# A change to a kernel

A Trainium2 kernel in raw Bass. Each change is traced through the code before it is run; then its result is given, and at the end why.

## The inputs

The reference program's inputs, by name, type and shape:

~~~text
L0_attn_x: float32 [16, 256, 128]
L0_attn_A_log: float32 [128, 16]
L0_attn_D_param: float32 [128]
L0_attn_W_bc: float32 [128, 32]
L0_attn_W_dt: float32 [128, 64]
L0_attn_W_dtproj: float32 [64, 128]
L0_attn_b_dtproj: float32 [128]
L0_ffn_gate_w: float32 [8, 128]
L0_ffn_w1: float32 [8, 128, 512]
L0_ffn_b1: float32 [8, 512]
L0_ffn_w2: float32 [8, 512, 128]
L0_ffn_b2: float32 [8, 128]
L1_attn_W_Q: float32 [128, 128]
L1_attn_W_K: float32 [128, 128]
L1_attn_W_V: float32 [128, 128]
L1_ffn_gamma: float32 [128]
L1_ffn_beta: float32 [128]
L1_ffn_Wg: float32 [8, 128]
L1_ffn_bg: float32 [8]
L1_ffn_W1: float32 [8, 512, 128]
L1_ffn_b1: float32 [8, 512]
L1_ffn_W2: float32 [8, 128, 512]
L1_ffn_b2: float32 [8, 128]
~~~

## The kernel

This version passes the check below. Parts that the changes do not touch are left out, as marked.

~~~python
from contextlib import ExitStack, contextmanager
import concourse.bass as bass
from concourse import mybir
ALU = mybir.AluOpType
ACT = mybir.ActivationFunctionType
AX_X = mybir.AxisListType.X
F32, F16, BF16 = mybir.dt.float32, mybir.dt.float16, mybir.dt.bfloat16
I32, U32 = mybir.dt.int32, mybir.dt.uint32
P = 128
SEQ, SLEN, D = 16, 256, 128
NTOK = SEQ * SLEN
TILES = NTOK // P
GROUPS = 8
TG = TILES // GROUPS
GC = TG * P
NS = 16
RANK = 64
NE = 8
HID = 512
HC = HID // P
HEADS, HD = 16, 8
LN_EPS = 1e-5
TOP_EPS = (1e-9, 1e-8)
BLOCKS = 72
FIRST = 2
BPG = BLOCKS // (GROUPS - FIRST)
ROWF = 2 * D + 2
STEPS = 16
BACK = 4
XR = 6
assert BLOCKS >= 2 * TILES + NE - 1 and BPG % XR == 0 and BPG + 4 <= STEPS
class Steps:
    def __init__(self, eng, sem):
        self.eng, self.sem, self.n, self.off = eng, sem, 0, 0
    def done(self, ins):
        ins.then_inc(self.sem, 1)
        self.n += 1
    def wait(self):
        self.eng.wait_ge(self.sem, self.off + self.n)
    def seq(self, ins):
        self.done(ins)
        self.wait()
    @contextmanager
    def loop(self, first, end, per):
        n0 = self.n
        with self.eng.Fori(first, end) as i:
            self.off = (i - first) * per
            yield i
        assert self.n == n0 + per, (self.n - n0, per)
        self.n, self.off = n0 + per * (end - first), 0
def hold_of(eng, held):
    return lambda: eng.sem_inc(held, 1)
def build(nc, a, out):
    ctx = ExitStack()
    with ctx:
        def sb(name, shape, dt=F32):
            return ctx.enter_context(nc.sbuf_tensor(name, shape, dt))
        def ps(name, shape, dt=F32):
            return ctx.enter_context(nc.psum_tensor(name, shape, dt))
        def sem(name):
            return ctx.enter_context(nc.semaphore(name))
        def dram(name, shape, dt):
            return nc.dram_tensor(name, shape, dt, kind="Internal").ap()
        slots_dram = [dram(f"slots{l}", [BLOCKS * P, ROWF], F16) for l in range(2)]
        NRES = 2 * NTOK
        res_dram = [dram(f"results{l}", [NRES, D], F32) for l in range(2)]
        x = sb("x", [P, TILES, D])
        xT = sb("xT", [P, NTOK])
        big = sb("big", [P, NTOK])
        parts = sb("parts", [P, NTOK], BF16)
        rows = sb("rows", [P, TILES, ROWF], F16)
        decay = sb("decay", [P, NS, GC])
        work = sb("work", [P, 8, GC])
        w1h = sb("w1h", [P, 2 * NE * HID], F16)
        w1l = sb("w1l", [P, 2 * NE * HID], F16)
        w2h = sb("w2h", [P, 2 * NE * HID], F16)
        w2l = sb("w2l", [P, 2 * NE * HID], F16)
        xrow = sb("xrow", [P, XR, ROWF], F16)
        xrT = sb("xrT", [P, 2, 2 * D], F16)
        hid = sb("hid", [P, 2, HID])
        hid_h = sb("hid_h", [P, 2, HID], F16)
        hid_l = sb("hid_l", [P, 2, HID], F16)
        res = sb("res", [P, XR, D])
        b1 = sb("b1", [P, 2 * NE * HC])
        idf = sb("idf", [P, P])
        idh = sb("idh", [P, P], F16)
        upper = sb("upper", [P, P], BF16)
        ones = sb("ones", [P, P], BF16)
        pick = sb("pick", [96, 2 * NS], BF16)
        wbc = sb("wbc", [P, 96])
        wdt = sb("wdt", [P, RANK])
        wdp = sb("wdp", [RANK, D])
        gate = sb("gate", [P, 2, NE])
        cols = sb("cols", [P, 2 + NS])
        avec = sb("avec", [P, NS])
        bgate = sb("bgate", [P, NE])
        stats = sb("stats", [P, TILES, 6])
        mean = sb("mean", [P, TILES])
        vare = sb("vare", [P, TILES])
        rstd = sb("rstd", [P, TILES])
        ntmp = sb("ntmp", [P, TILES])
        logits = sb("logits", [P, TILES, NE])
        mask = sb("mask", [P, TILES * NE], BF16)
        count_i = sb("count_i", [P, BLOCKS], I32)
        count = sb("count", [P, BLOCKS])
        topw = sb("topw", [P, 2, TILES])
        slot = sb("slot", [P, 2, TILES], I32)
        eid = sb("eid", [1, BLOCKS], I32)
        pb = ps("pb", [P, 4, GC])
        py = ps("py", [P, GC])
        px = ps("px", [P, 2 * D], F16)
        ph = ps("ph", [P, HID])
        po = ps("po", [P, GC])
        s_x = sem("s_x")
# ... lines 115 to 128 left out
        s_ones = sem("s_ones")
        s_held = [sem(f"s_held{i}") for i in range(3)]
        s_aexp = sem("s_aexp")
        s_avec = sem("s_avec")
        s_whi, s_wlo = sem("s_whi"), sem("s_wlo")
        s_var, s_rstd = sem("s_var"), sem("s_rstd")
        s_xn = sem("s_xn")
        s_xnT = sem("s_xnT")
        s_xT = sem("s_xT")
        s_lg = sem("s_lg")
        s_bc, s_parts = sem("s_bc"), sem("s_parts")
        s_low, s_lowout = sem("s_low"), sem("s_lowout")
        s_pre = sem("s_pre")
        s_soft = sem("s_soft")
        s_delta = sem("s_delta")
        s_rhi = sem("s_rhi")
        s_rlo = sem("s_rlo")
        s_mask, s_rank = sem("s_mask"), sem("s_rank")
        s_expin, s_expout = sem("s_expin"), sem("s_expout")
        s_topw = sem("s_topw")
        s_slot = sem("s_slot")
        s_bb, s_cb = sem("s_bb"), sem("s_cb")
        s_bx = sem("s_bx")
        s_a = sem("s_a")
        s_scan = sem("s_scan")
        s_prod = sem("s_prod")
        s_ysum = sem("s_ysum")
        s_yT, s_yTT = sem("s_yT"), sem("s_yTT")
        s_att = sem("s_att")
        s_xr, s_xrout = sem("s_xr"), sem("s_xrout")
        s_l1, s_gelu, s_hl = sem("s_l1"), sem("s_gelu"), sem("s_hl")
        s_l2, s_res = sem("s_l2"), sem("s_res")
        s_x1 = sem("s_x1")
        s_add = sem("s_add")
        s_norm = sem("s_norm")
        s_xf, s_gb = sem("s_xf"), sem("s_gb")
        s_xg = sem("s_xg")
        s_qkv, s_v = sem("s_qkv"), sem("s_v")
        s_qks, s_qke = sem("s_qks"), sem("s_qke")
        s_tran = sem("s_tran")
        s_p1, s_tsum = sem("s_p1"), sem("s_tsum")
        block = ctx.enter_context(nc.Block())
        decay_all = decay[:, :, :].rearrange("p a c -> p (a c)")
        stage = decay_all.rearrange("p (s c) -> p s c", s=8)
        rows_id = rows[:, :, :].rearrange("p t c -> p (t c)").bitcast(I32).rearrange(
            "p (t c) -> p t c", t=TILES)[:, :, D]
        b2 = rows[:, :, :].rearrange("p t c -> p (t c)").bitcast(F32)[:, 0:NE * D]
        parts_f = parts[:, :].bitcast(F32)
        wqkv = parts_f[:, 0:3 * D]
        gb = parts_f[:, 3 * D:5 * D].rearrange("p (k d) -> p k d", k=2)
        fill = xrow[:, 0, :]
        tmp_a = hid_h[:, :, :].rearrange("p r c -> p (r c)").bitcast(F32)
        tmp_b = hid_l[:, :, :].rearrange("p r c -> p (r c)").bitcast(F32)
        yT = work[:, 7, :]
        xTg = work[:, 6, :]
        fill_id = fill[:, :].bitcast(I32)[:, D:D + 1]
        work_all = work[:, :, :].rearrange("p a c -> p (a c)")
        xn = work_all.rearrange("p (t c) -> p t c", c=D)
        x_all = x[:, :, :].rearrange("p t c -> p (t c)")
        xf = big[:, :].rearrange("p (t c) -> p t c", t=TILES)
        logits_all = logits[:, :, :].rearrange("p t k -> p (t k)")
        low = res[:, :, :].rearrange("p r c -> p (r c)")[0:RANK, 0:GC]
        product = decay_all.rearrange("p (k t c) -> p k t c", k=2, t=TG)
        SMALL = 13
        def ids_of(r):
            return xrow[:, r, :].bitcast(I32)[:, D:D + 1]
        def group(g):
            return bass.ds(g * GC, GC)
        def tile(g, t):
            return bass.ds(g * GC + t * P, P)
        def col(i):
            return bass.ds(i, 1)
        def blockno(l, g, j):
            return (g - FIRST) * BPG + (j + l * BLOCKS)
        def turn(l, g, j):
            return (g - FIRST) * (BPG // XR) + (j // XR + l * (BLOCKS // XR))
        def turned(par):
            return ph[:, :] if par else py[:, :]
        def xfT(par):
            return tmp_b[:, :] if par else tmp_a[:, :]
        def hidden(l, j):
            return py if l == 1 and j % 2 else ph
        def expert(e, g, j):
            return e.value_load(eid[0:1, col((g - FIRST) * BPG + j)], min_val=0, max_val=NE - 1)
        @block.sync
        def _(e):
            e.dma_start(x[:, :, :], a["x"].rearrange("(t p) d -> p t d", p=P)).then_inc(s_x, 16)
            small = [(wbc[:, 32 * q:32 * q + 32], a["W_bc"]) for q in range(3)]
            small += [(wdt[:, :], a["W_dt"]), (wdp[:, :], a["W_dtproj"]), (gate[:, 0, :], a["gate_0"]),
                      (gate[:, 1, :], a["gate_1"]), (cols[:, 0:1], a["b_dt"]),
                      (cols[:, 1:2], a["D_param"]), (cols[:, 2:2 + NS], a["A_log"]),
                      (b1[:, 0:NE * HC], a["b1_0"]), (b1[:, NE * HC:2 * NE * HC], a["b1_1"]),
                      (bgate[:, :], a["bg"].to_broadcast([P, NE]))]
            assert len(small) == SMALL
            for dst, src in small:
                e.dma_start(dst, src).then_inc(s_small, 16)
            for i in range(2 * NE):
                l, n = i // NE, i % NE
                if i >= 8:
                    e.wait_ge(s_wlo, i - 7)
                e.dma_start(stage[:, i % 8, 0:HID], a[f"w1_{l}"][n]).then_inc(s_stage[i % 8], 16)
                e.dma_start(stage[:, i % 8, HID:2 * HID], a[f"w2_{l}"][n]).then_inc(s_stage[i % 8], 16)
            e.wait_ge(s_const, 1)
            for l in range(2):
                e.dma_start(slots_dram[l].rearrange("(b p) c -> p b c", p=P),
                            fill[:, :].unsqueeze(1).to_broadcast([P, BLOCKS, ROWF])).then_inc(s_zeroed[l], 16)
            for l in range(2):
                e.wait_ge(s_disp[l], 16 * 2 * TILES)
                e.dma_start(b2, a[f"b2_{l}"].to_broadcast([P, NE * D])).then_inc(s_b2, 16)
                def block_rows(g, j, used):
                    if used:
                        e.wait_ge(s_sent[j % XR], turn(l, g, j) * 16)
                    e.dma_start(xrow[:, j % XR, :], slots_dram[l][bass.ds(blockno(0, g, j) * P, P), :])\
                        .then_inc(s_row[j % XR], 16)
                for j in range(BPG):
                    block_rows(FIRST, j, l * BPG + j >= XR)
                with e.Fori(FIRST + 1, GROUPS) as g:
                    for j in range(BPG):
                        block_rows(g, j, True)
                for r in range(XR):
                    e.wait_ge(s_sent[r], 16 * (l + 1) * (BLOCKS // XR))
                e.wait_ge(s_att, (l + 1) * GROUPS + 1)
                if l == 0:
                    for dst, src in ((wqkv, a["wqkv"]), (gb[:, 0, :], a["gamma"].to_broadcast([P, D])),
                                     (gb[:, 1, :], a["beta"].to_broadcast([P, D]))):
                        e.dma_start(dst, src).then_inc(s_late, 16)
                with e.Fori(0, GROUPS // BACK) as turn_:
                    for q in range(BACK):
                        g = turn_ * BACK + q
                        e.wait_ge(s_x1, g + (1 + l * GROUPS))
                        for k in range(2):
                            e.dma_start(decay[:, 2 * q + k, :].rearrange("p (t c) -> p t c", t=TG),
                                        res_dram[l][bass.ds(g * GC + k * NTOK, GC), :].rearrange(
                                            "(t p) c -> p t c", p=P)).then_inc(s_back[q], 16)
        @block.gpsimd
        def _(e):
# ... lines 265 to 284 left out
            def rows_low(l, g):
                hi, lo = (rows[:, bass.ds(g * TG, TG), k * D:(k + 1) * D] for k in range(2))
                e.tensor_tensor(lo, (xf if l else xn)[:, bass.ds(g * TG, TG), :], hi, ALU.subtract).then_inc(s_rlo, 1)
            for i in range(2 * NE):
                if i % 2 == 0:
                    e.wait_ge(s_rhi, i // 2 + 1)
                    rows_low(0, i // 2)
                e.wait_ge(s_whi, i + 1)
                sl = slice(i * HID, (i + 1) * HID)
                e.tensor_tensor(w1l[:, sl], stage[:, i % 8, 0:HID], w1h[:, sl], ALU.subtract)
                e.tensor_tensor(w2l[:, sl], stage[:, i % 8, HID:2 * HID], w2h[:, sl], ALU.subtract).then_inc(s_wlo, 1)
            for l in range(2):
                if l == 1:
                    with e.Fori(0, GROUPS) as g:
                        e.wait_ge(s_xn, g + (GROUPS + 1))
                        hold()
                        e.tensor_tensor(x_all[:, group(g)], x_all[:, group(g)], work_all[:, group(g)],
                                        ALU.add).then_inc(s_add, 1)
                    with e.Fori(0, GROUPS) as g:
                        e.wait_ge(s_rhi, g + (GROUPS + 1))
                        hold()
# ... lines 306 to 310 left out
                for k in range(2):
# ... lines 312 to 314 left out
                    if k == 0:
                        e.wait_ge(s_disp[l], 16 * TILES)
                        st.seq(e.iota(rows_id, pattern=[[P, TILES]], base=NTOK, channel_multiplier=1))
                with e.Fori(FIRST, GROUPS) as g:
                    for j in range(BPG):
                        e.wait_ge(s_res, blockno(l, g, j) + 2)
                        hold()
                        e.indirect_dma_start(res_dram[l], bass.IndirectOffsetOnAxis(ids_of(j % XR), 0),
# ... lines 323 to 325 left out
        def _(e):
            st = Steps(e, s_act)
            hold = hold_of(e, s_held[1])
            for free in (s_xrout, s_gelu, s_v):
                e.sem_inc(free, 1)
            e.wait_ge(s_small, 16 * SMALL)
            e.activation(avec[:, :], cols[:, 2:2 + NS], ACT.Exp).then_inc(s_aexp, 1)
            def rstd_of(n):
                e.wait_ge(s_var, n)
                st.seq(e.activation(ntmp[:, :], vare[:, :], ACT.Ln))
                e.activation(rstd[:, :], ntmp[:, :], ACT.Exp, scale=-0.5).then_inc(s_rstd, 1)
            def gate_exp(n):
                e.wait_ge(s_expin, n)
                e.activation(logits_all, logits_all, ACT.Exp).then_inc(s_expout, 1)
            rstd_of(1)
            def channels_out(g):
                e.wait_ge(s_xnT, g + 1)
                e.copy(xT[:, group(g)], py[:, :]).then_inc(s_xT, 1)
            def rows_high(l, g):
                hi = rows[:, bass.ds(g * TG, TG), 0:D]
                if l == 0:
                    e.wait_ge(s_xn, g + 1)
                    e.copy(hi, xn[:, bass.ds(g * TG, TG), :]).then_inc(s_rhi, 1)
                else:
                    e.wait_ge(s_gb, g + 1)
                    hold()
                    e.copy(hi, xf[:, bass.ds(g * TG, TG), :]).then_inc(s_rhi, 1)
            def low_out(g):
                e.wait_ge(s_low, g + 1)
                if g > 0:
                    e.wait_ge(s_pre, g)
                e.copy(low, pb[0:RANK, 3, :]).then_inc(s_lowout, 1)
            def softplus(g):
                e.wait_ge(s_pre, g + 1)
                st.seq(e.activation(tmp_a[:, :], ph[:, :], ACT.Abs, bias=cols[:, 0:1]))
                st.seq(e.activation(tmp_a[:, :], tmp_a[:, :], ACT.Exp, scale=-1.0))
                e.wait_ge(s_delta, g + 1)
                e.activation(tmp_b[:, :], tmp_a[:, :], ACT.Ln, bias=1.0).then_inc(s_soft, 1)
            def weights_high(i):
                e.wait_ge(s_stage[i % 8], 32 * (i // 8 + 1))
                sl = slice(i * HID, (i + 1) * HID)
                e.copy(w1h[:, sl], stage[:, i % 8, 0:HID])
                e.copy(w2h[:, sl], stage[:, i % 8, HID:2 * HID]).then_inc(s_whi, 1)
            channels_out(0)
            for g in range(GROUPS):
                rows_high(0, g)
                low_out(g)
                weights_high(2 * g)
                if g + 1 < GROUPS:
                    channels_out(g + 1)
                softplus(g)
                weights_high(2 * g + 1)
            gate_exp(1)
            def decay_of(g, n):
                e.wait_ge(s_scan, g * NS + (n + 1))
                hold()
                e.activation(decay[:, n, :], big[:, group(g)], ACT.Exp, scale=avec[:, n:n + 1]).then_inc(s_a, 1)
            def block_in(l, g, j):
                e.wait_ge(s_xr, blockno(l, g, j) + 1)
                e.copy(xrT[:, j % 2, :], px[:, :]).then_inc(s_xrout, 1)
            def block_gelu(l, g, j):
                en = expert(e, g, j)
                e.wait_ge(s_hl, blockno(l, g, j) + 1)
                e.wait_ge(s_l1, blockno(l, g, j) + 1)
                hold()
                for c in range(HC):
                    ins = e.activation(hid[:, j % 2, c * P:(c + 1) * P], hidden(l, j)[:, c * P:(c + 1) * P], ACT.Gelu,
                                       bias=b1[:, col(en * HC + (l * NE * HC + c))])
                ins.then_inc(s_gelu, 1)
            def blocks_at(l, g, i):
                if i < BPG:
                    block_in(l, g, i)
                if 1 <= i < 1 + BPG:
                    block_gelu(l, g, i - 1)
            def scan_group(g, with_blocks, last=False):
                if with_blocks:
                    for i in range(BPG + 1):
                        blocks_at(0, g, i)
                if not last:
                    for n in range(NS):
                        decay_of(g + 1, n)
            e.wait_ge(s_wlo, 2 * NE)
            e.wait_ge(s_avec, 1)
            for n in range(NS):
                decay_of(0, n)
            with e.Fori(0, FIRST) as g:
                scan_group(g, False)
            with e.Fori(FIRST, GROUPS - 1) as g:
                scan_group(g, True)
            scan_group(GROUPS - 1, True, last=True)
            rstd_of(2)
            def normalise(g):
                for t in range(TG):
                    ins = e.activation(work_all[:, tile(g, t)], x_all[:, tile(g, t)], ACT.Identity,
                                       bias=ntmp[:, col(g * TG + t)], scale=rstd[:, col(g * TG + t)])
                ins.then_inc(s_xn, 1)
            e.wait_ge(s_norm, 1)
            normalise(0)
            normalise(1)
            with e.Fori(0, GROUPS // 2 - 1) as pair:
                for par in range(2):
                    g = pair * 2 + par
                    e.wait_ge(s_xnT, g + (GROUPS + 1))
                    hold()
                    e.copy(xT[:, group(g)], turned(par)).then_inc(s_xT, 1)
                    normalise(g + 2)
            for g in range(GROUPS - 2, GROUPS):
                e.wait_ge(s_xnT, g + (GROUPS + 1))
                e.copy(xT[:, group(g)], turned(g % 2)).then_inc(s_xT, 1)
            rstd_of(3)
            with e.Fori(0, GROUPS // 2) as pair:
                for par in range(2):
                    g = pair * 2 + par
                    rows_high(1, g)
                    e.wait_ge(s_xnT, g + (2 * GROUPS + 1))
                    e.wait_ge(s_lg, g + (GROUPS - 1))
                    e.copy(xfT(par), turned(par)).then_inc(s_xT, 1)
            gate_exp(2)
            def head_input(g):
                e.wait_ge(s_qkv, g + 1)
                hold()
                e.copy(xTg, xT[:, group(g)]).then_inc(s_xg, 1)
            def v_out(g):
                e.wait_ge(s_qkv, g + 2)
                e.copy(work[:, 2, :].rearrange("p (t c) -> p t c", t=TG), pb[:, :, 2 * D:3 * D]).then_inc(s_v, 1)
            def head_exps(g):
                for k in range(2):
                    e.wait_ge(s_qks, g * 2 + (k + 2))
                    e.activation(work[:, k, :], work[:, k, :], ACT.Exp).then_inc(s_qke, 1)
            def head_group(g, with_blocks, last=False):
                for i in range(STEPS):
                    if with_blocks:
                        blocks_at(1, g, i)
                    if i == 0:
                        head_exps(g)
                    if i == 8 and not last:
                        head_input(g + 1)
                    if i == 13 and not last:
                        v_out(g + 1)
            e.wait_ge(s_topw, 2)
            head_input(0)
            v_out(0)
            with e.Fori(0, FIRST) as g:
                head_group(g, False)
            with e.Fori(FIRST, GROUPS - 1) as g:
                head_group(g, True)
            head_group(GROUPS - 1, True, last=True)
            with e.Fori(0, GROUPS) as g:
                e.wait_ge(s_x1, g + (GROUPS + BACK + 1))
                e.dma_start(out[bass.ds(g * GC, GC), :].rearrange("(t p) d -> p t d", p=P),
                            x[:, bass.ds(g * TG, TG), :]).then_inc(s_out, 16)
            e.wait_ge(s_out, 16 * GROUPS)
        @block.tensor
        def _(e):
            e.sem_inc(s_qkv, 1)
            e.wait_ge(s_const, 1)
            e.wait_ge(s_small, 16 * SMALL)
            def to_channels(src, g, dst=py):
                for t in range(TG):
                    ins = e.transpose(dst[:, t * P:(t + 1) * P], src[:, tile(g, t)], idf[:, :])
                ins.then_inc(s_xnT, 1)
            def gate_logits(l, g, src):
                for t in range(TG):
                    at = (g * TG + t) * NE
                    ins = e.matmul(po[:, at:at + NE], src[:, tile(g, t)] if l == 0 else
                                   src[:, t * P:(t + 1) * P], gate[:, l, :], start=True, stop=True)
                ins.then_inc(s_lg, 1)
            def ranks(l):
                e.wait_ge(s_mask, l + 1)
                e.matmul(pb[:, 0, 0:TILES * NE], upper[:, :], mask[:, :], start=True, stop=True)
                e.matmul(pb[:, 1, 0:TILES * NE], ones[:, :], mask[:, :], start=True, stop=True).then_inc(s_rank, 1)
            e.wait_ge(s_xn, 1)
            to_channels(work_all, 0)
            for g in range(GROUPS):
                e.wait_ge(s_xT, g + 1)
                if g > 0:
                    e.wait_ge(s_lowout, g)
                e.matmul(pb[0:RANK, 3, :], wdt[:, :], xT[:, group(g)], start=True, stop=True).then_inc(s_low, 1)
                if g > 0:
                    e.wait_ge(s_parts, g)
                e.matmul(pb[0:96, 2, :], wbc[:, :], xT[:, group(g)], start=True, stop=True).then_inc(s_bc, 1)
                gate_logits(0, g, xT)
                if g + 1 < GROUPS:
                    e.wait_ge(s_xn, g + 2)
                    to_channels(work_all, g + 1)
                e.wait_ge(s_lowout, g + 1)
                e.wait_ge(s_delta, g + 1)
# ... lines 513 to 515 left out
            def spread(g, n, bank, ready, c):
                e.matmul(pb[:, bank, :], pick[:, c + n:c + n + 1].to_broadcast([96, P]), parts[0:96, group(g)],
                         start=True, stop=True).then_inc(ready, 1)
            def b_row(g, n):
                if 2 <= n < 4:
                    e.wait_ge(s_bx, g * NS + (n - 1))
                spread(g, n, n % 2, s_bb, 0)
            def c_row(g, n):
                if n >= 2:
                    e.wait_ge(s_prod, g * NS + (n - 1))
                spread(g, n, 2 + n % 2, s_cb, NS)
            def y_sum(g, n):
                if n >= NS - 2:
                    e.wait_ge(s_prod, g * NS + (n + 1))
                if n == 0:
                    e.wait_ge(s_att, g + 1)
                e.matmul(py[:, :], idf[:, :], work[:, 4 + n % 2, :], start=(n == 0), stop=(n == NS - 1))\
                    .then_inc(s_ysum, 1)
            def block_turn(l, g, j):
                e.wait_ge(s_row[j % XR], turn(l, g, j) * 16 + 16)
                e.wait_ge(s_xrout, blockno(l, g, j) + 1)
                for k in range(2):
                    ins = e.transpose(px[:, k * D:(k + 1) * D], xrow[:, j % XR, k * D:(k + 1) * D], idh[:, :])
                ins.then_inc(s_xr, 1)
            block_expert = {}
            def block_up(l, g, j):
                en = block_expert[j] = expert(e, g, j)
                if j == BPG - 1:
                    e.wait_ge(s_xrout, blockno(l, g, j) + 2)
                e.wait_ge(s_gelu, blockno(l, g, j) + 1 - l)
                xh, xl = xrT[:, j % 2, 0:D], xrT[:, j % 2, D:2 * D]
                for c in range(HC):
                    at = bass.ds(en * HID + (l * NE * HID + c * P), P)
                    o = hidden(l, j)[:, c * P:(c + 1) * P]
                    e.matmul(o, w1h[:, at], xh, start=True, stop=False)
                    e.matmul(o, w1h[:, at], xl, start=False, stop=False)
                    ins = e.matmul(o, w1l[:, at], xh, start=False, stop=True)
                ins.then_inc(s_l1, 1)
            def block_down(l, g, j):
                en = block_expert[j]
                e.wait_ge(s_hl, blockno(l, g, j) + 3)
                e.wait_ge(s_res, blockno(l, g, j) + 1)
                for c in range(HC):
                    at = bass.ds(en * HID + (l * NE * HID + c * P), P)
                    hh, hl = hid_h[:, j % 2, c * P:(c + 1) * P], hid_l[:, j % 2, c * P:(c + 1) * P]
                    e.matmul(po[:, 0:D], hh, w2h[:, at], start=(c == 0), stop=False)
                    e.matmul(po[:, 0:D], hh, w2l[:, at], start=False, stop=False)
                    ins = e.matmul(po[:, 0:D], hl, w2h[:, at], start=False, stop=(c == HC - 1))
                ins.then_inc(s_l2, 1)
            def blocks_at(l, g, i):
                if i < BPG:
                    block_turn(l, g, i)
                if 1 <= i < 1 + BPG:
                    block_up(l, g, i - 1)
                if 3 <= i < 3 + BPG:
                    block_down(l, g, i - 3)
            def scan_group(g, with_blocks):
                b_row(g, 0)
                b_row(g, 1)
                for n in range(NS):
                    c_row(g, n)
                    if n + 2 < NS:
                        b_row(g, n + 2)
                    if n >= 2:
                        y_sum(g, n - 2)
                    if with_blocks:
                        blocks_at(0, g, n)
                y_sum(g, NS - 2)
                y_sum(g, NS - 1)
                e.wait_ge(s_yT, g + 1)
                for t in range(TG):
                    ins = e.transpose(py[:, t * P:(t + 1) * P], yT[:, t * P:(t + 1) * P], idf[:, :])
                ins.then_inc(s_yTT, 1)
            with e.Fori(0, FIRST) as g:
                scan_group(g, False)
            with e.Fori(FIRST, GROUPS) as g:
                scan_group(g, True)
            for g in range(GROUPS):
# ... lines 594 to 608 left out
            def head_products(g):
                e.wait_ge(s_tran, g + 1)
                e.wait_ge(s_xg, g + 1)
                for t in range(TG):
                    ins = e.matmul(pb[:, t, 0:3 * D], xTg[:, t * P:(t + 1) * P], wqkv[:, :], start=True, stop=True)
                ins.then_inc(s_qkv, 1)
            def head_sum(g, quarter):
                if quarter == 0:
                    e.wait_ge(s_p1, g + 1)
                o = pb[:, 0, 0:TG * HD * HD].rearrange("p (t c) -> p t c", t=TG)
                for h in range(quarter * (HEADS // 4), (quarter + 1) * (HEADS // 4)):
                    ins = e.matmul(o, idf[:, :], product[:, 0, :, h * HD * HD:(h + 1) * HD * HD],
                                   start=(h == 0), stop=(h == HEADS - 1))
                if quarter == 3:
                    ins.then_inc(s_tsum, 1)
            def head_group(g, with_blocks, last=False):
                for i in range(STEPS):
                    if with_blocks:
                        blocks_at(1, g, i)
                    if 6 <= i < 10:
                        head_sum(g, i - 6)
                    if i == 12 and not last:
                        head_products(g + 1)
            head_products(0)
            with e.Fori(0, FIRST) as g:
                head_group(g, False)
            with e.Fori(FIRST, GROUPS - 1) as g:
                head_group(g, True)
            head_group(GROUPS - 1, True, last=True)
        @block.vector
        def _(e):
            st = Steps(e, s_dve)
            hold = hold_of(e, s_held[2])
            e.sem_inc(s_scan, NS)
            e.sem_inc(s_x1, BACK)
            e.sem_inc(s_hl, 2)
            for free in (s_delta, s_res, s_att, s_qks, s_tran):
                e.sem_inc(free, 1)
            def stats_of(src, g):
                for t in range(TG):
                    ins = e.bn_stats(stats[:, bass.ds(g * TG + t, 1), :].rearrange("p a c -> p (a c)"),
                                     src[:, tile(g, t)])
                return ins
            def moments(n):
                m_even, q_even, m_odd, q_odd = (stats[:, :, i] for i in (1, 2, 4, 5))
                e.tensor_tensor(mean[:, :], m_even, m_odd, ALU.add)
                st.seq(e.tensor_tensor(ntmp[:, :], m_even, m_odd, ALU.subtract))
                st.seq(e.tensor_tensor(ntmp[:, :], ntmp[:, :], ntmp[:, :], ALU.mult))
                st.seq(e.tensor_tensor(vare[:, :], q_even, q_odd, ALU.add))
# ... lines 658 to 666 left out
            def normalise(dst, src, g):
                for t in range(TG):
                    ins = e.tensor_scalar(dst[:, tile(g, t)], src[:, tile(g, t)],
                                          mean[:, col(g * TG + t)],
                                          rstd[:, col(g * TG + t)], ALU.subtract, ALU.mult)
                return ins
            def route(l):
                full, scratch = [P, TILES, NE], [0]
                def place(n):
                    scratch[0] += n
                    return work_all[:, scratch[0] - n:scratch[0]]
                def tk(v):
                    return v.rearrange("p (t k) -> p t k", t=TILES)
# ... lines 680 to 697 left out
                e.tensor_tensor(logits[:, :, :], logits[:, :, :], top[:, :, 0:1].to_broadcast(full),
                                ALU.subtract).then_inc(s_expin, 1)
                e.wait_ge(s_rank, l + 1)
                rank, tot = tk(pb[:, 0, 0:TILES * NE]), tk(pb[:, 1, 0:TILES * NE])
# ... lines 702 to 710 left out
                st.seq(e.tensor_tensor_scan(ends, ones[:, 0:NE], per, 0.0, ALU.mult, ALU.add))
                st.seq(e.tensor_tensor(base, ends, per, ALU.subtract))
                st.seq(e.tensor_scalar(base, base, float(P), None, ALU.mult))
                st.seq(e.tensor_tensor(dest, rank, upto, ALU.add))
                st.seq(e.tensor_tensor(dest, dest, totals, ALU.subtract))
                st.seq(e.tensor_tensor(dest, dest, base.unsqueeze(1).to_broadcast(full), ALU.add))
                for k, chosen in enumerate((first, second)):
# ... lines 718 to 748 left out
            e.wait_ge(s_x, 16)
            with st.loop(0, GROUPS, 1) as g:
                st.done(stats_of(x_all, g))
            st.wait()
# ... lines 753 to 756 left out
            e.tensor_scalar(avec[:, :], avec[:, :], -1.0, None, ALU.mult).then_inc(s_avec, 1)
            def scan_input(g):
                e.wait_ge(s_bc, g + 1)
                hold()
                pg, left = parts[0:96, group(g)], hid[0:96, 0, :]
                st.seq(e.tensor_copy(pg, pb[0:96, 2, :]))
                e.tensor_tensor(left, pb[0:96, 2, :], pg, ALU.subtract).then_inc(s_parts, 1)
                e.wait_ge(s_parts, g + 1)
                hold()
                e.tensor_copy(parts[32:64, group(g)], hid[32:64, 0, :])
                st.seq(e.tensor_copy(parts[64:96, group(g)], hid[64:96, 0, :]))
                st.seq(e.tensor_tensor(hid[64:96, 0, :], hid[64:96, 0, :], parts[64:96, group(g)], ALU.subtract))
                hold()
                st.seq(e.tensor_copy(parts[64:96, group(g)], hid[64:96, 0, :]))
                e.wait_ge(s_soft, g + 1)
                st.seq(e.tensor_scalar(big[:, group(g)], ph[:, :], cols[:, 0:1], 0.0, ALU.add, ALU.max))
                e.tensor_tensor(big[:, group(g)], big[:, group(g)], tmp_b[:, :], ALU.add).then_inc(s_delta, 1)
                st.seq(e.engine_nop())
            AHEAD = 2
            for g in range(AHEAD):
                normalise(work_all, x_all, g).then_inc(s_xn, 1)
            with st.loop(0, GROUPS - AHEAD, 6) as g:
                normalise(work_all, x_all, g + AHEAD).then_inc(s_xn, 1)
                scan_input(g)
            for g in range(GROUPS - AHEAD, GROUPS):
                scan_input(g)
            e.wait_ge(s_rlo, GROUPS)
            e.wait_ge(s_lg, GROUPS)
            st.seq(e.tensor_copy(logits_all, po[:, 0:TILES * NE]))
            route(0)
            def block_split(l, g, j):
                e.wait_ge(s_gelu, blockno(l, g, j) + 2)
                st.seq(e.tensor_copy(hid_h[:, j % 2, :], hid[:, j % 2, :]))
                e.tensor_tensor(hid_l[:, j % 2, :], hid[:, j % 2, :], hid_h[:, j % 2, :], ALU.subtract).then_inc(s_hl, 1)
            def block_out(l, g, j):
                en = expert(e, g, j)
                e.wait_ge(s_l2, blockno(l, g, j) + 1)
                e.tensor_tensor(res[:, j % XR, :], po[:, 0:D], b2[:, bass.ds(en * D, D)], ALU.add).then_inc(s_res, 1)
            def blocks_at(l, g, i):
                if 4 <= i < 4 + BPG:
                    block_out(l, g, i - 4)
                if 2 <= i < 2 + BPG:
                    block_split(l, g, i - 2)
            def scan_group(g, with_blocks):
                dx = work[:, 6, :]
                st.seq(e.tensor_tensor(dx, big[:, group(g)], xT[:, group(g)], ALU.mult))
                def drive(n):
                    e.wait_ge(s_bb, g * NS + (n + 1))
                    if n >= 2:
                        e.wait_ge(s_scan, g * NS + (n - 1 + NS))
                    e.tensor_tensor(work[:, n % 2, :], dx, pb[:, n % 2, :], ALU.mult).then_inc(s_bx, 1)
                def scan(n):
                    e.wait_ge(s_a, g * NS + (n + 1))
                    e.wait_ge(s_bx, g * NS + (n + 1))
                    if n >= 2:
                        e.wait_ge(s_prod, g * NS + (n - 1))
                    for h in range(GC // SLEN):
                        sl = slice(h * SLEN, (h + 1) * SLEN)
                        ins = e.tensor_tensor_scan(work[:, 2 + n % 2, sl], decay[:, n, sl], work[:, n % 2, sl],
                                                   0.0, ALU.mult, ALU.add)
                    ins.then_inc(s_scan, 1)
                def weigh(n):
                    e.wait_ge(s_cb, g * NS + (n + 1))
                    e.wait_ge(s_scan, g * NS + (n + 1 + NS))
                    if n >= 2:
                        e.wait_ge(s_ysum, g * NS + (n - 1))
                    e.tensor_tensor(work[:, 4 + n % 2, :], work[:, 2 + n % 2, :], pb[:, 2 + n % 2, :],
                                    ALU.mult).then_inc(s_prod, 1)
                drive(0)
                for n in range(NS):
                    if n + 1 < NS:
                        drive(n + 1)
                    scan(n)
                    if n >= 1:
                        weigh(n - 1)
                    if with_blocks:
                        blocks_at(0, g, n)
                weigh(NS - 1)
                e.wait_ge(s_ysum, g * NS + NS)
                e.scalar_tensor_tensor(out=yT, in0=xT[:, group(g)], scalar=cols[:, 1:2], in1=py[:, :],
                                       op0=ALU.mult, op1=ALU.add).then_inc(s_yT, 1)
                e.wait_ge(s_yTT, g + 1)
                e.tensor_tensor(x_all[:, group(g)], x_all[:, group(g)], py[:, :], ALU.add).then_inc(s_att, 1)
            with st.loop(0, FIRST, 1) as g:
                scan_group(g, False)
            e.wait_ge(s_b2, 16)
            with st.loop(FIRST, GROUPS, 1 + BPG) as g:
                scan_group(g, True)
            with st.loop(0, GROUPS // BACK, 2 * BACK) as turn_:
                for q in range(BACK):
                    combine(0, turn_, q)
                    st.done(stats_of(x_all, turn_ * BACK + q))
            st.wait()
            moments(2)
            e.scalar_tensor_tensor(out=ntmp[:, :], in0=mean[:, :], scalar=-1.0, in1=rstd[:, :],
                                   op0=ALU.mult, op1=ALU.mult).then_inc(s_norm, 1)
            with st.loop(0, GROUPS, 1) as g:
                e.wait_ge(s_xn, g + (GROUPS + 1))
                hold()
                st.done(stats_of(work_all, g))
            st.wait()
            moments(3)
            e.wait_ge(s_late, 48)
            def experts_input(g, step):
                for t in range(TG):
                    at, i = tile(g, t), col(g * TG + t)
                    if step == 0:
                        ins = e.scalar_tensor_tensor(out=big[:, at], in0=work_all[:, at], scalar=mean[:, i],
                                                     in1=gb[:, 0, :], op0=ALU.subtract, op1=ALU.mult)
                    else:
                        ins = e.scalar_tensor_tensor(out=big[:, at], in0=big[:, at], scalar=rstd[:, i],
                                                     in1=gb[:, 1, :], op0=ALU.mult, op1=ALU.add)
                return ins
            experts_input(0, 0).then_inc(s_xf, 1)
            with e.Fori(0, GROUPS - 1) as g:
                experts_input(g + 1, 0).then_inc(s_xf, 1)
                e.wait_ge(s_xf, g + 1)
                hold()
# ... lines 875 to 884 left out
            def heads_at(g, i):
                psq = pb[:, :, 0:D].rearrange("p t (h d) -> p t h d", d=HD)
                psk = pb[:, :, D:2 * D].rearrange("p t (h d) -> p t d h", d=HD)
                if i == 0:
                    e.wait_ge(s_v, g + 2)
                    e.tensor_reduce(qmax.rearrange("p (t h) -> p t h", t=TG), psq, AX_X, ALU.max)
                    st.seq(e.tensor_reduce(kmax.rearrange("p (t d) -> p t d", t=TG), psk, AX_X, ALU.max))
                    e.tensor_tensor(q_.rearrange("p (t h d) -> p t h d", t=TG, d=HD), psq,
                                    qmax.rearrange("p (t h) -> p t h", t=TG).unsqueeze(3).to_broadcast(
                                        [P, TG, HEADS, HD]), ALU.subtract).then_inc(s_qks, 1)
                    e.tensor_tensor(k_.rearrange("p (t h d) -> p t h d", t=TG, d=HD),
                                    pb[:, :, D:2 * D].rearrange("p t (h d) -> p t h d", d=HD),
                                    kmax.rearrange("p (t d) -> p t d", t=TG).unsqueeze(2).to_broadcast(
                                        [P, TG, HEADS, HD]), ALU.subtract).then_inc(s_qks, 1)
                if i == 2:
                    e.wait_ge(s_qke, g * 2 + 2)
                    e.tensor_reduce(qsum, q_.rearrange("p (c d) -> p c d", d=HD), AX_X, ALU.add)
                    st.seq(e.tensor_reduce(ksum.rearrange("p (t d) -> p t d", t=TG),
                                           k_.rearrange("p (t h d) -> p t d h", t=TG, d=HD), AX_X, ALU.add))
                    e.reciprocal(qsum, qsum)
                    st.seq(e.reciprocal(ksum, ksum))
                if 2 <= i < 2 + TG:
                    t = i - 2
                    full = [P, HEADS, HD, HD]
                    kt = k_[:, t * D:(t + 1) * D].rearrange("p (h d) -> p h d", d=HD).unsqueeze(3).to_broadcast(full)
                    vt = v_[:, t * D:(t + 1) * D].rearrange("p (h d) -> p h d", d=HD).unsqueeze(2).to_broadcast(full)
                    ins = e.tensor_tensor(product[:, 0, t, :].rearrange("p (h d c) -> p h d c", d=HD, c=HD),
                                          kt, vt, ALU.mult)
                    if t == TG - 1:
                        ins.then_inc(s_p1, 1)
                if i == 10:
                    e.wait_ge(s_tsum, g + 1)
                    e.tensor_tensor(t_[:, 0:TG * HD * HD].rearrange("p (c d) -> p c d", d=HD),
                                    pb[:, 0, 0:TG * HD * HD].rearrange("p (c d) -> p c d", d=HD),
                                    ksum.unsqueeze(2).to_broadcast([P, TG * HD, HD]), ALU.mult).then_inc(s_tran, 1)
                    e.wait_ge(s_tran, g + 2)
                if 10 <= i < 10 + TG:
                    t = i - 10
                    full = [P, HEADS, HD, HD]
                    qt = q_[:, t * D:(t + 1) * D].rearrange("p (h d) -> p h d", d=HD).unsqueeze(2).to_broadcast(full)
                    tt = t_[:, t * HD * HD:(t + 1) * HD * HD].rearrange("p (d c) -> p c d", d=HD)\
                        .unsqueeze(1).to_broadcast(full)
                    ins = e.tensor_tensor(product[:, 1, t, :].rearrange("p (h c d) -> p h c d", d=HD, c=HD),
                                          qt, tt, ALU.mult)
                    st.done(ins)
                if i == 10 + TG:
                    st.wait()
                    st.seq(e.tensor_reduce(o_, product[:, 1, :, :].rearrange("p t (c d) -> p (t c) d", d=HD),
                                           AX_X, ALU.add))
                    o3 = o_.rearrange("p (c d) -> p c d", d=HD)
                    st.seq(e.tensor_tensor(o3, o3, qsum.unsqueeze(2).to_broadcast([P, TG * HEADS, HD]), ALU.mult))
                    e.tensor_tensor(x_all[:, group(g)], x_all[:, group(g)], o_, ALU.add).then_inc(s_att, 1)
            with st.loop(0, FIRST, 9) as g:
                for i in range(STEPS):
                    heads_at(g, i)
            e.wait_ge(s_b2, 32)
            with st.loop(FIRST, GROUPS, 9 + BPG) as g:
                for i in range(STEPS):
                    heads_at(g, i)
                    blocks_at(1, g, i)
            with st.loop(0, GROUPS // BACK, BACK) as turn_:
                for q in range(BACK):
                    combine(1, turn_, q)
def kernel(**inputs):
    import numpy as np
    import concourse.bacc as bacc
    from concourse.bass_utils import run_bass_kernel_spmd
    L0, L1 = "L0_attn_", "L1_attn_"
    v = {k: np.asarray(w) for k, w in inputs.items()}
    def columns(b):
        return b.reshape(NE, HC, P).transpose(2, 0, 1).reshape(P, NE * HC)
    arrays = {
        "x": v[L0 + "x"].reshape(NTOK, D), "A_log": v[L0 + "A_log"], "D_param": v[L0 + "D_param"].reshape(D, 1),
        "W_bc": v[L0 + "W_bc"], "W_dt": v[L0 + "W_dt"], "W_dtproj": v[L0 + "W_dtproj"],
        "b_dt": v[L0 + "b_dtproj"].reshape(D, 1), "gate_0": v["L0_ffn_gate_w"].T, "gate_1": v["L1_ffn_Wg"].T,
        "w1_0": v["L0_ffn_w1"],
        "w2_0": v["L0_ffn_w2"].reshape(NE, HC, P, D).transpose(0, 2, 1, 3).reshape(NE, P, HID),
        "b1_0": columns(v["L0_ffn_b1"]), "b2_0": v["L0_ffn_b2"].reshape(1, NE * D),
        "wqkv": np.concatenate([v[L1 + "W_Q"].T, v[L1 + "W_K"].T, v[L1 + "W_V"].T], axis=1),
        "gamma": v["L1_ffn_gamma"].reshape(1, D), "beta": v["L1_ffn_beta"].reshape(1, D),
        "bg": v["L1_ffn_bg"].reshape(1, NE), "w1_1": v["L1_ffn_W1"].transpose(0, 2, 1),
        "w2_1": v["L1_ffn_W2"].reshape(NE, D, HC, P).transpose(0, 3, 2, 1).reshape(NE, P, HID),
        "b1_1": columns(v["L1_ffn_b1"]), "b2_1": v["L1_ffn_b2"].reshape(1, NE * D),
    }
    arrays = {k: np.ascontiguousarray(w) for k, w in arrays.items()}
    nc = bacc.Bacc("TRN2", target_bir_lowering=False, num_devices=1)
    aps = {k: nc.dram_tensor("in_" + k, w.shape, mybir.dt.from_np(w.dtype), kind="ExternalInput").ap()
           for k, w in arrays.items()}
    out = nc.dram_tensor("out", [NTOK, D], F32, kind="ExternalOutput").ap()
# ... lines 974 to 977 left out
~~~

## The check

Each version is built for the chip and then run in the instruction-level simulator with its race detector on. The run must end, and the outputs must be finite and agree with the reference within bounds. A version can fail by a data race, a semaphore race, a deadlock, NaN or inf, wrong values, a read of memory that it has not written, or a refusal by the build. The simulator fills memory that was never written with NaN and refuses most reads of bytes that still belong to an earlier tile.

## Change 1, to the kernel above

~~~diff
--- before.py
+++ after.py
@@ -27,6 +27,7 @@
 ROWF = 2 * D + 2
 STEPS = 16
 BACK = 4
+HR = 3
 XR = 6
 assert BLOCKS >= 2 * TILES + NE - 1 and BPG % XR == 0 and BPG + 4 <= STEPS
 class Steps:
@@ -78,7 +79,7 @@
         xrow = sb("xrow", [P, XR, ROWF], F16)
         xrT = sb("xrT", [P, 2, 2 * D], F16)
         hid = sb("hid", [P, 2, HID])
-        hid_h = sb("hid_h", [P, 2, HID], F16)
+        hid_h = sb("hid_h", [P, HR, HID], F16)
         hid_l = sb("hid_l", [P, 2, HID], F16)
         res = sb("res", [P, XR, D])
         b1 = sb("b1", [P, 2 * NE * HC])
@@ -157,6 +158,7 @@
         s_att = sem("s_att")
         s_xr, s_xrout = sem("s_xr"), sem("s_xrout")
         s_l1, s_gelu, s_hl = sem("s_l1"), sem("s_gelu"), sem("s_hl")
+        s_hh = sem("s_hh")
         s_l2, s_res = sem("s_l2"), sem("s_res")
         s_x1 = sem("s_x1")
         s_add = sem("s_add")
@@ -177,7 +179,7 @@
         wqkv = parts_f[:, 0:3 * D]
         gb = parts_f[:, 3 * D:5 * D].rearrange("p (k d) -> p k d", k=2)
         fill = xrow[:, 0, :]
-        tmp_a = hid_h[:, :, :].rearrange("p r c -> p (r c)").bitcast(F32)
+        tmp_a = hid_h[:, 0:2, :].rearrange("p r c -> p (r c)").bitcast(F32)
         tmp_b = hid_l[:, :, :].rearrange("p r c -> p (r c)").bitcast(F32)
         yT = work[:, 7, :]
         xTg = work[:, 6, :]
@@ -392,6 +394,9 @@
                     ins = e.activation(hid[:, j % 2, c * P:(c + 1) * P], hidden(l, j)[:, c * P:(c + 1) * P], ACT.Gelu,
                                        bias=b1[:, col(en * HC + (l * NE * HC + c))])
                 ins.then_inc(s_gelu, 1)
+                e.wait_ge(s_gelu, blockno(l, g, j) + 2)
+                e.wait_ge(s_l2, blockno(l, g, j) + 1)
+                e.copy(hid_h[:, j % HR, :], hid[:, j % 2, :]).then_inc(s_hh, 1)
             def blocks_at(l, g, i):
                 if i < BPG:
                     block_in(l, g, i)
@@ -478,6 +483,7 @@
         @block.tensor
         def _(e):
             e.sem_inc(s_qkv, 1)
+            e.sem_inc(s_l2, HR)
             e.wait_ge(s_const, 1)
             e.wait_ge(s_small, 16 * SMALL)
             def to_channels(src, g, dst=py):
@@ -557,7 +563,7 @@
                 e.wait_ge(s_res, blockno(l, g, j) + 1)
                 for c in range(HC):
                     at = bass.ds(en * HID + (l * NE * HID + c * P), P)
-                    hh, hl = hid_h[:, j % 2, c * P:(c + 1) * P], hid_l[:, j % 2, c * P:(c + 1) * P]
+                    hh, hl = hid_h[:, j % HR, c * P:(c + 1) * P], hid_l[:, j % 2, c * P:(c + 1) * P]
                     e.matmul(po[:, 0:D], hh, w2h[:, at], start=(c == 0), stop=False)
                     e.matmul(po[:, 0:D], hh, w2l[:, at], start=False, stop=False)
                     ins = e.matmul(po[:, 0:D], hl, w2h[:, at], start=False, stop=(c == HC - 1))
@@ -785,12 +791,11 @@
             st.seq(e.tensor_copy(logits_all, po[:, 0:TILES * NE]))
             route(0)
             def block_split(l, g, j):
-                e.wait_ge(s_gelu, blockno(l, g, j) + 2)
-                st.seq(e.tensor_copy(hid_h[:, j % 2, :], hid[:, j % 2, :]))
-                e.tensor_tensor(hid_l[:, j % 2, :], hid[:, j % 2, :], hid_h[:, j % 2, :], ALU.subtract).then_inc(s_hl, 1)
+                e.wait_ge(s_hh, blockno(l, g, j) + 1)
+                e.tensor_tensor(hid_l[:, j % 2, :], hid[:, j % 2, :], hid_h[:, j % HR, :], ALU.subtract).then_inc(s_hl, 1)
             def block_out(l, g, j):
                 en = expert(e, g, j)
-                e.wait_ge(s_l2, blockno(l, g, j) + 1)
+                e.wait_ge(s_l2, blockno(l, g, j) + (HR + 1))
                 e.tensor_tensor(res[:, j % XR, :], po[:, 0:D], b2[:, bass.ds(en * D, D)], ALU.add).then_inc(s_res, 1)
             def blocks_at(l, g, i):
                 if 4 <= i < 4 + BPG:
@@ -840,7 +845,7 @@
             with st.loop(0, FIRST, 1) as g:
                 scan_group(g, False)
             e.wait_ge(s_b2, 16)
-            with st.loop(FIRST, GROUPS, 1 + BPG) as g:
+            with st.loop(FIRST, GROUPS, 1) as g:
                 scan_group(g, True)
             with st.loop(0, GROUPS // BACK, 2 * BACK) as turn_:
                 for q in range(BACK):
@@ -938,7 +943,7 @@
                 for i in range(STEPS):
                     heads_at(g, i)
             e.wait_ge(s_b2, 32)
-            with st.loop(FIRST, GROUPS, 9 + BPG) as g:
+            with st.loop(FIRST, GROUPS, 9) as g:
                 for i in range(STEPS):
                     heads_at(g, i)
                     blocks_at(1, g, i)
~~~

### Trace

1. The diff in order.
- `HR = 3` is added.
- `hid_h` grows from 2 to HR slots of [P, HID] F16.
- Semaphore `s_hh` is new.
- `tmp_a` becomes slots 0:2 of `hid_h`.
- ACT `block_gelu` gains waits on `s_gelu` and `s_l2`, and a copy `hid[j%2]` -> `hid_h[j%HR]` that increments `s_hh`.
- PE adds `sem_inc(s_l2, HR)` at its start.
- PE `block_down` reads `hid_h[j % HR]`.
- DVE `block_split` loses the copy and its `st.seq`, and waits on `s_hh`.
- DVE `block_out` waits on `s_l2` at `blockno + HR + 1`.
- Two `st.loop` counts drop by BPG.

2. Constants: NTOK = 4096, TILES = 32, TG = 4, GC = 512, BPG = 72/6 = 12. As 12 % 3 = 0 and 12 % 2 = 0, slot numbers by j continue evenly across groups and layers: j = 11 uses slot 2, and the next group's j = 0 uses slot 0.

3. Space: growth is 512 × 2 = 1024 bytes per partition. Is there room?
- x, xT, big: 49152. parts: 57344. rows (32·258·2 = 16512): 73856. decay: 106624. work: 123008. Four weight arrays (65536): 188544.
- xrow 3096: 191640. xrT: 192664. hid: 196760. hid_h, now 3072: 199832. hid_l: 201880. res: 204952.
- b1, idf, idh, upper, ones (1536): 206488. pick, wbc, wdt, wdp (1216): 207704. gate, cols, avec, bgate (232): 207936.
- stats: 208704. Four statistics (512): 209216. logits: 210240. mask: 210752. The two counts (576): 211328. topw, slot (512): 211840. eid: 212128.

The Trainium skill's SBUF page gives about 208 KiB usable after the descriptor scratch, which is 212992 bytes. Against that figure the margin is 864. Rounding every tensor up to 128 bytes costs 104 (xrow) + 64 + 64 + 56 + 64 + 96 + 96·3 = 736, and still leaves 128. It fits, though a larger builder reserve would matter.

4. Alias `tmp_a`: slots 0:2 hold 1024 F16 = 512 F32 = GC, contiguous in the partition, so shapes match. Could an old use collide with ACT's new writes? In layer 0 the last `Ln` reads `tmp_a` and increments `s_soft`. DVE waits for it before the last `s_delta`, then reaches `s_expin`, on which ACT waits in `gate_exp(1)`. In layer 1 `xfT(0)` is read by PE gate matmuls. The first layer 1 copy is behind `s_l1` from a later PE matmul, and the skill's TensorE page says matmuls complete in program order. Closed on both sides.

5. Is `hid` complete when the copy reads it? `s_gelu` starts at 1. Block B waits for B + 2, so B + 1 real increments, the last from its own fourth activation. ScalarE is strict FIFO, and the wait names the last of the four. The copy is F32 to F16, SBUF to SBUF, legal on ACT.

6. Is the `hid_h` slot free? `s_l2` starts at 3, and block B waits for B + 1.
- B = 0, 1, 2 need 1, 2, 3: met by the initial increment, fresh slots.
- B = 3 needs 4: down(0) done, the last PE reader of slot 0.
- B = 12 needs 13: ten downs, 0..9; slot 0 was last used by 9.
- B = 143 needs 144: downs 0..140.

The other reader is DVE split(B-3). `block_gelu` already waits `s_hl >= B + 1` with 2 initial, so splits 0..B-2 are done. Closed.

7. Is `hid_h` written before DVE and PE read it? Split B waits `s_hh >= B + 1`; `s_hh` has no initial value and one increment per block, so copy B has landed, and behind it gelu B. Down B waits `s_hl >= B + 3`, hence split B, hence copy B. All three engines index `j % HR`. No stale slot appears.

8. `hid` reuse: gelu B overwrites the slot of B-2, read by ACT's copy(B-2) and by split(B-2). The `s_hl` wait covers the split, and that split waited on `s_hh` for the copy.

9. `hid_l[j % 2]`: with the `st.seq` gone, what orders split(j) behind down(j-2)? In DVE `blocks_at`, step i = j + 2 runs `block_out(j-2)` first. Its wait is `s_l2 >= B(j-2) + 4`, that is 3 initial plus down(j-2). At j = 0 of a later group, outs 10 and 11 ran at steps 14 and 15 of the previous one. STEPS and NS are 16, so they exist. The same chain orders the earlier subtract into that slot.

10. `s_l2` arithmetic in `block_out`: B = 0 needs 4, B = 143 needs 147, and the total is 3 + 144 = 147. Could the initial increment confuse a waiter? It is issued on PE before any matmul, and only PE increments this semaphore in printed lines, so a value above 3 can come only from downs.

11. Does the ACT wait on `s_l2` form a cycle? copy(j) follows gelu(j), which needs up(j) at PE step j + 1. PE issues down(j-3) at step j, before it. So when `s_l1` lets gelu(j) through, the `s_l2` value is already on its way without ACT's help. down(j-3) itself needs split(j-3) and out(j-4), at DVE steps j-1 and j; split(j-2) at step j needs only copy(j-2), already issued by ACT. At j = 11 the last up is at PE step 12, downs end at 14, outs at 15. No cycle.

12. Step counts: `scan_group` keeps one `seq` (dx); loop count 1 agrees. In `heads_at`: step 0 has one, step 2 two, steps 10..13 four `done`, step 14 two, nine in all. The assert holds. Did the deleted waits guard other DVE work? drive, scan and weigh each wait on `s_bb`, `s_scan`, `s_prod` or `s_ysum`; the heads have their own counted waits; `res` reuse runs through `s_sent`, `s_row`, transpose, up, down and `s_l2`. None leaned on the split's wait.

13. combine, moments, route and kernel are partly left out, as are the head buffer definitions; the printed lines show no other use of `s_l2` or `hid_h`.

14. Weighing: the riskiest new access is ACT's write to `hid_h[j % HR]` under PE's reads, closed by `e.wait_ge(s_l2, blockno(l, g, j) + 1)` with the initial 3. Remaining doubt is the SBUF margin. The forecast is a pass.

Verdict before the run: it passes the check (chance of passing: 86 in 100).

### Result

The version passed the check.

## Why change 1 passed

A near version failed with a data race:

~~~text
RaceCondition: Single-core race (core 0)
WRITE(hid_h) without proper synchronization with prior op READ(hid_h) which is PE instruction #252, but this WRITE is only synchronized with PE instructions through #250.
Prior Instruction I-4975 :  PE Matmult out=[dt.float32@po_set:[[512, 128], [1, 128]]] in=[dt.float16@w2l_set:R[PE_tmp_4973][[8192, 128], [1, 128]], dt.float16@hid_h_set:[[1024, 128], [1, 128]]] start_tensor_calc=False stop_tensor_calc=False tile_size=(128, 128) tile_position=(0, 0) 
Current Instruction I-1826 : ACT TensorCopy wait:S[s_gelu]>=R[Activation_tmp_1777] out=[dt.float16@hid_h_set:[[1024, 128], [1, 512]]] in=[dt.float32@hid_set:[[1024, 128], [1, 512]]]  update:S[s_hh]++1
~~~

From that version to this one (the hunks that bear on the fault; one other is left out):

~~~diff
--- before.py
+++ after.py
@@ -28,4 +28,5 @@
 STEPS = 16
 BACK = 4
+HR = 3
 XR = 6
 assert BLOCKS >= 2 * TILES + NE - 1 and BPG % XR == 0 and BPG + 4 <= STEPS
@@ -79,5 +80,5 @@
         xrT = sb("xrT", [P, 2, 2 * D], F16)
         hid = sb("hid", [P, 2, HID])
-        hid_h = sb("hid_h", [P, 2, HID], F16)
+        hid_h = sb("hid_h", [P, HR, HID], F16)
         hid_l = sb("hid_l", [P, 2, HID], F16)
         res = sb("res", [P, XR, D])
@@ -395,5 +396,6 @@
                 ins.then_inc(s_gelu, 1)
                 e.wait_ge(s_gelu, blockno(l, g, j) + 2)
-                e.copy(hid_h[:, j % 2, :], hid[:, j % 2, :]).then_inc(s_hh, 1)
+                e.wait_ge(s_l2, blockno(l, g, j) + 1)
+                e.copy(hid_h[:, j % HR, :], hid[:, j % 2, :]).then_inc(s_hh, 1)
             def blocks_at(l, g, i):
                 if i < BPG:
@@ -482,4 +484,5 @@
         def _(e):
             e.sem_inc(s_qkv, 1)
+            e.sem_inc(s_l2, HR)
             e.wait_ge(s_const, 1)
             e.wait_ge(s_small, 16 * SMALL)
@@ -561,5 +564,5 @@
                 for c in range(HC):
                     at = bass.ds(en * HID + (l * NE * HID + c * P), P)
-                    hh, hl = hid_h[:, j % 2, c * P:(c + 1) * P], hid_l[:, j % 2, c * P:(c + 1) * P]
+                    hh, hl = hid_h[:, j % HR, c * P:(c + 1) * P], hid_l[:, j % 2, c * P:(c + 1) * P]
                     e.matmul(po[:, 0:D], hh, w2h[:, at], start=(c == 0), stop=False)
                     e.matmul(po[:, 0:D], hh, w2l[:, at], start=False, stop=False)
@@ -790,8 +793,8 @@
             def block_split(l, g, j):
                 e.wait_ge(s_hh, blockno(l, g, j) + 1)
-                e.tensor_tensor(hid_l[:, j % 2, :], hid[:, j % 2, :], hid_h[:, j % 2, :], ALU.subtract).then_inc(s_hl, 1)
+                e.tensor_tensor(hid_l[:, j % 2, :], hid[:, j % 2, :], hid_h[:, j % HR, :], ALU.subtract).then_inc(s_hl, 1)
             def block_out(l, g, j):
                 en = expert(e, g, j)
-                e.wait_ge(s_l2, blockno(l, g, j) + 1)
+                e.wait_ge(s_l2, blockno(l, g, j) + (HR + 1))
                 e.tensor_tensor(res[:, j % XR, :], po[:, 0:D], b2[:, bass.ds(en * D, D)], ALU.add).then_inc(s_res, 1)
             def blocks_at(l, g, i):
~~~

The easiest place to break was the Scalar copy into `hid_h`, because PE still reads the slot's previous block. `block_down(j-2)` stands in the same PE step as `block_up(j)`, but after it. The `s_l1` wait that releases gelu(j) therefore says nothing about down(j-2).

The passing kernel made the copy on Vector, after `block_out(j-2)` had waited on `s_l2`. That protected the two-slot buffer.

The near version put the copy on Scalar with `j % 2` and only the `s_gelu` wait before it. Its message names the pair: a PE Matmult reading `hid_h` (with `w2l`), #252, against the ACT TensorCopy, synchronised only through #250. #250 is likely an up matmul.

With `j % HR` the slot's last PE reader is down(j-3), issued at PE step j, ahead of up(j) at step j+1. `e.wait_ge(s_l2, blockno(l, g, j) + 1)`, with 3 added at the start, also requires it: block 3 needs 4, so down(0) has finished.

The Vector reader, split(j-3), is covered by `block_gelu`'s `s_hl` wait. The deciding rule, that a write must be ordered behind the earlier read, comes from the message; the counts come from the code.

On a chip. No chip run of this version is shown, and a pass in the simulator leaves that open.

The trace in hindsight. The forecast was right. Step 6 decided it: block 12 needs 13, so ten downs, 0 to 9, and block 143 needs 144, so downs 0 to 140, each ending with the slot's last reader. Step 11 supplies the PE order, down(j-3) before up(j), which makes the wait free of a cycle and which the near version lacked for down(j-2).

The space total, 212128 bytes, recounts the same, and the pass settles that the build accepted it. It also settles that the lower loop counts agree with the assert. Step 13 notes left-out lines without resting the verdict on them.

To carry over. When a copy into a rotating buffer moves to another engine, check which wait on the old engine covered the slot's last reader, and whether the new engine's waits and the slot count cover that reader too.
